# Placement of the second-layernorm variance activations in the ScalarE instruction stream (attention loop and its tail)

A Trainium2 kernel in raw Bass, reviewed for correctness before it was run.

## The reference

~~~python
import numpy as np
import jax
import jax.numpy as jnp
def _softmax(x, axis=-1):
    return jax.nn.softmax(x, axis=axis)
def _gelu(x):
    return jax.nn.gelu(x, approximate=True)
def _silu(x):
    return jax.nn.silu(x)
def _sigmoid(x):
    return jax.nn.sigmoid(x)
def _layernorm(x, axis=-1, eps=1e-05):
    m = jnp.mean(x, axis=axis, keepdims=True)
    v = jnp.var(x, axis=axis, keepdims=True)
    return (x - m) / jnp.sqrt(v + eps)
def _scatter_add(tgt, idx, src, axis=0):
    return tgt.at[idx].add(src)
def _segment_sum(src, seg, n):
    return jax.ops.segment_sum(src, seg, n)
kernel_name = 'mk_flamingo_gated_d1_seqx_r8_4a3878'
def setup_inputs(seed: int=0):
    np.random.seed(seed)
    _w = jnp.asarray
    def _rec_inputs():
        import jax
        import jax.numpy as jnp
        _rk = jax.random.key(seed)
        x = -0.0002928 + 1 * jax.random.normal(jax.random.fold_in(_rk, 1), (16, 128, 128), jnp.float32)
        _lenS = 128 - jax.random.randint(jax.random.fold_in(_rk, 7), (16,), 0, max(1, 128 // 4) + 1, jnp.int32)
        _lenS2 = 128 - jax.random.randint(jax.random.fold_in(_rk, 8), (16,), 0, max(1, 128 // 4) + 1, jnp.int32)
        _ctx_1024P = jax.random.normal(jax.random.fold_in(_rk, 11), (16, 16, 128), jnp.float32)
        _ctx_1024c = jax.random.dirichlet(jax.random.fold_in(_rk, 511), 0.3 * jnp.ones((16,), jnp.float32), (16, 128))
        _ctx_1024t = jnp.einsum('bsk,bkd->bsd', _ctx_1024c, _ctx_1024P)
        _ctx_1024t = _ctx_1024t * jax.lax.rsqrt(jnp.mean(jnp.square(_ctx_1024t)) + 1e-12) * 0.953939
        ctx_1024 = -1.39393e-06 + 0.999914 * (_ctx_1024t + 0.3 * jax.random.normal(jax.random.fold_in(_rk, 611), (16, 128, 128), jnp.float32))
        _g = jax.random.normal(jax.random.fold_in(_rk, 9001), (2, 1), jnp.float32)
        _g = jnp.sign(_g) * jnp.maximum(jnp.abs(_g), 1.0) + (_g == 0) * 1.0
        g_xattn = _g[0]
        g_ffn = _g[1]
        return (x, ctx_1024, g_xattn, g_ffn)
    x, ctx_1024, g_xattn, g_ffn = _rec_inputs()
    def _L0_xattn_setup():
        import jax, jax.numpy as jnp
        import numpy as np
        D = 128
        H = 16
        HD = D // H
        SCALE = float(np.sqrt(HD))
        key = jax.random.key(seed)
        ks = jax.random.split(key, 12)
        B, T = (2, 256)
        std = 1.0 / np.sqrt(D)
        return {'query': jax.random.normal(ks[0], (B, T, D), jnp.float32), 'key_': jax.random.normal(ks[1], (B, T, D), jnp.float32), 'value': jax.random.normal(ks[2], (B, T, D), jnp.float32), 'Wq': jax.random.normal(ks[3], (D, D), jnp.float32) * std, 'bq': jax.random.normal(ks[4], (D,), jnp.float32) * std, 'Wk': jax.random.normal(ks[5], (D, D), jnp.float32) * std, 'bk': jax.random.normal(ks[6], (D,), jnp.float32) * std, 'Wv': jax.random.normal(ks[7], (D, D), jnp.float32) * std, 'bv': jax.random.normal(ks[8], (D,), jnp.float32) * std, 'Wo': jax.random.normal(ks[9], (D, D), jnp.float32) * std, 'bo': jax.random.normal(ks[10], (D,), jnp.float32) * std}
    _L0_xattn_all = _L0_xattn_setup()
    _L0_xattn_in = {k: v for k, v in _L0_xattn_all.items() if k in ('Wq', 'bq', 'Wk', 'bk', 'Wv', 'bv', 'Wo', 'bo')}
    del _L0_xattn_all
    def _L0_ffn_setup():
        import jax, jax.numpy as jnp
        import numpy as np
        B, S, D, E, K = (4, 256, 128, 8, 2)
        H = 4 * D
        key = jax.random.key(seed)
        ks = jax.random.split(key, 4)
        sc = lambda n: 1.0 / np.sqrt(n)
        return {'x': jax.random.normal(ks[0], (B, S, D), jnp.float32), 'gate_w': jax.random.normal(ks[1], (D, E), jnp.float32) * sc(D), 'gate_b': jnp.zeros((E,), jnp.float32), 'w1': jax.random.normal(ks[2], (E, D, H), jnp.float32) * sc(D), 'b1': jnp.zeros((E, H), jnp.float32), 'w2': jax.random.normal(ks[3], (E, H, D), jnp.float32) * sc(H), 'b2': jnp.zeros((E, D), jnp.float32)}
    _L0_ffn_all = _L0_ffn_setup()
    _L0_ffn_in = {k: v for k, v in _L0_ffn_all.items() if k in ('gate_w', 'gate_b', 'w1', 'b1', 'w2', 'b2')}
    del _L0_ffn_all
    return {'x': x, 'ctx_1024': ctx_1024, 'g_xattn': g_xattn, 'g_ffn': g_ffn, 'L0_xattn_Wq': _L0_xattn_in['Wq'], 'L0_xattn_bq': _L0_xattn_in['bq'], 'L0_xattn_Wk': _L0_xattn_in['Wk'], 'L0_xattn_bk': _L0_xattn_in['bk'], 'L0_xattn_Wv': _L0_xattn_in['Wv'], 'L0_xattn_bv': _L0_xattn_in['bv'], 'L0_xattn_Wo': _L0_xattn_in['Wo'], 'L0_xattn_bo': _L0_xattn_in['bo'], 'L0_ffn_gate_w': _L0_ffn_in['gate_w'], 'L0_ffn_gate_b': _L0_ffn_in['gate_b'], 'L0_ffn_w1': _L0_ffn_in['w1'], 'L0_ffn_b1': _L0_ffn_in['b1'], 'L0_ffn_w2': _L0_ffn_in['w2'], 'L0_ffn_b2': _L0_ffn_in['b2']}
def reference(x, ctx_1024, g_xattn, g_ffn, L0_xattn_Wq, L0_xattn_bq, L0_xattn_Wk, L0_xattn_bk, L0_xattn_Wv, L0_xattn_bv, L0_xattn_Wo, L0_xattn_bo, L0_ffn_gate_w, L0_ffn_gate_b, L0_ffn_w1, L0_ffn_b1, L0_ffn_w2, L0_ffn_b2):
    import jax
    import jax.numpy as jnp
    def _L0_xattn_ref(query, key_, value, Wq, bq, Wk, bk, Wv, bv, Wo, bo):
        import jax, jax.numpy as jnp
        import numpy as np
        D = 128
        H = 16
        HD = D // H
        SCALE = float(np.sqrt(HD))
        B, Tq, _ = query.shape
        Q = (query @ Wq.T + bq).reshape(B, Tq, H, HD).transpose(0, 2, 1, 3)
        K = (key_ @ Wk.T + bk).reshape(B, -1, H, HD).transpose(0, 2, 1, 3)
        V = (value @ Wv.T + bv).reshape(B, -1, H, HD).transpose(0, 2, 1, 3)
        scores = jnp.einsum('bhqd,bhkd->bhqk', Q, K) / SCALE
        attn = jax.nn.softmax(scores, axis=-1)
        ctx = jnp.einsum('bhqk,bhkd->bhqd', attn, V)
        ctx = ctx.transpose(0, 2, 1, 3).reshape(B, Tq, D)
        return ctx @ Wo.T + bo
    def _L0_ffn_ref(x, gate_w, gate_b, w1, b1, w2, b2):
        import jax, jax.numpy as jnp
        import numpy as np
        B, S, D, E, K = (4, 256, 128, 8, 2)
        H = 4 * D
        Bx, Sx, Dx = x.shape
        n_exp = w1.shape[0]
        logits = jnp.einsum('bsd,de->bse', x, gate_w) + gate_b
        scores = jax.nn.softmax(logits, axis=-1)
        topk_s, topk_i = jax.lax.top_k(scores, K)
        onehot = jax.nn.one_hot(topk_i, n_exp, dtype=scores.dtype)
        dispatch = jnp.einsum('bske,bsk->bse', onehot, topk_s)
        xf = x.reshape(-1, Dx)
        wf = dispatch.reshape(-1, n_exp)
        out = jnp.zeros_like(xf)
        for i in range(n_exp):
            wi = wf[:, i:i + 1]
            h = jax.nn.relu(xf * wi @ w1[i] + b1[i])
            y = h @ w2[i] + b2[i]
            out = jnp.where(wi > 0, y, out)
        return out.reshape(Bx, Sx, Dx)
    x = x + jnp.tanh(g_xattn[0]) * _L0_xattn_ref(_layernorm(x, axis=-1), ctx_1024, ctx_1024, L0_xattn_Wq, L0_xattn_bq, L0_xattn_Wk, L0_xattn_bk, L0_xattn_Wv, L0_xattn_bv, L0_xattn_Wo, L0_xattn_bo)
    x = x + jnp.tanh(g_ffn[0]) * _L0_ffn_ref(_layernorm(x, axis=-1), L0_ffn_gate_w, L0_ffn_gate_b, L0_ffn_w1, L0_ffn_b1, L0_ffn_w2, L0_ffn_b2)
    return x
_drawn_inputs = setup_inputs
def setup_inputs(seed=0):
    import zlib
    import numpy as np
    out = dict(_drawn_inputs(seed))
    spreads = {'L0_ffn_gate_b': (0.0, 0.1), 'L0_ffn_b1': (0.0, 0.1), 'L0_ffn_b2': (0.0, 0.1)}
    factors = {}
    for name, (base, spread) in spreads.items():
        noise = np.random.default_rng([zlib.crc32(name.encode()), seed]).standard_normal(out[name].shape)
        drawn = base * np.exp(spread * noise) if base else spread * noise
        out[name] = jnp.asarray(drawn.astype(out[name].dtype))
    for name, factor in factors.items():
        out[name] = (out[name] * factor).astype(out[name].dtype)
    return out
~~~

## The kernel before

This version passed the check below.

Parts that the change does not touch are left out, as marked.

~~~python
import numpy as np
import concourse.bass as bass
from concourse import mybir
from contextlib import ExitStack
SEQS, QLEN, D = 16, 128, 128
HEADS, HD = 16, 8
EXPERTS, HID = 8, 512
TOKENS = SEQS * QLEN
P = 128
CHUNK = 4
CT = CHUNK * QLEN
CHUNKS = SEQS // CHUNK
PAIRS = HEADS // 2
TERMS = 6
SLOTS = 8
HALVES = 2
ROWS = 64
RING = 2
NPART = 3
VW = HD + 1
VZ = 2 * VW
HC = HID // P
CAP = TOKENS + P
TILES = TOKENS // P + EXPERTS - 1
MEAN_AT = D + EXPERTS
XW = MEAN_AT + 1
RW = 144
SCALE_AT, SHIFT_AT, TOKEN_AT = XW, XW + 1, XW + 2
WROW = HID + HC * D + HC
WARM = 10
EPS = 1e-5
EXP_LEAST = -87.33654475
GROUP = CHUNK
GROUPS = SEQS // GROUP
EARLY = -(-((SEQS - GROUP) * QLEN - EXPERTS * (P - 1)) // P)
LATE = TILES - EARLY
FIRST_PACK = (("wk", D), ("bk", 1), ("wq", D), ("bq", 1), ("ident", P), ("bv", 1))
VALUE_PACK = (("wv", D),)
LATE_PACK = (("wo", D), ("wog", EXPERTS + 1), ("gate_w", EXPERTS), ("centre", P), ("wo_rows", D), ("bo_col", 1),
             ("expert_no", EXPERTS), ("region", EXPERTS), ("upto", EXPERTS * EXPERTS), ("tiles_no", TILES),
             ("token_no", SEQS), ("row_no", 1), ("spare", RW))
HALF_PACK = (("identb", P), ("before", P))
ROW_PACK = (("bo", D), ("bog", EXPERTS + 1), ("gate_b", EXPERTS), ("gates", 2))
TERM_PARTS = {"q": (0, 1, 2, 0, 1, 0), "k": (0, 0, 0, 1, 1, 2)}
def build(nc, io):
    fp32, bf16 = mybir.dt.float32, mybir.dt.bfloat16
    i32, u32 = mybir.dt.int32, mybir.dt.uint32
    ALU, ACT, AX = mybir.AluOpType, mybir.ActivationFunctionType, mybir.AxisListType
    ds = bass.ds
    rows_dram = nc.dram_tensor("rows_dram", [EXPERTS * CAP + P, RW], fp32, kind="Internal").ap()
    with ExitStack() as ctx:
        def sb(name, shape, dt=fp32):
            return ctx.enter_context(nc.sbuf_tensor(name, shape, dt))
        def sem(name):
            return ctx.enter_context(nc.semaphore(name))
# ... lines 56 to 121 left out
        R, LOADS, FETCH = 6, 12, 4
        FLYING, HELD = 2, 3
# ... lines 124 to 137 left out
        pairs = [ctx.enter_context(nc.psum_tensor(f"pair{i}", [P, 2 * CT], fp32)) for i in range(3)]
        act_bank, dve_bank = (ctx.enter_context(nc.psum_tensor(f"bank{i}", [P, CT], fp32)) for i in (6, 7))
# ... lines 140 to 210 left out
        ALL_STACK = 16 * TERMS
        LAG_MT, LAG_S2, LAG_PV, LAG_HT = 1, 3, 4, 5
        ACT_ROWS = 2
        DVE_MOMENTS = (11, 14, 15)
        FRONT_K, FRONT_Q, FRONT_G = {2: 2, 6: 3}, {3: 2, 7: 3}, {4: 2, 8: 3}
        ROUTE, PLACE = {9: 0, 13: 1}, {11: 0, 15: 1}
        def items(n):
            return [n - lag if 0 <= n - lag < SEQS else None for lag in (0, LAG_MT, LAG_S2, LAG_PV, LAG_HT)]
        def pair_uses():
            for n in range(SEQS):
# ... lines 221 to 260 left out
        def _(sp):
# ... lines 262 to 269 left out
            def fill(n, c, k):
                if k == 0:
                    sp.wait_ge(s_high[n], c + 1)
                elif k == 1 and c == 0:
                    sp.wait_ge(s_mid[n], 1)
                else:
# ... lines 276 to 333 left out
        def _(pool):
            order = Order(pool, s_pool)
            G = nc.gpsimd
# ... lines 337 to 339 left out
            G.memset(vall[:, :, :, VZ + VW + HD:2 * VZ], 1.0)
            G.memset(vall[:, :, :, HD:VW], 1.0).then_inc(s_vzero, 1)
            def powers(c):
                pool.wait_ge(s_veps, c + 1)
                G.tensor_tensor(rstd[:, chunk(c)], veps[:, chunk(c)], power[:, chunk(c)], ALU.pow).then_inc(s_rstd, 1)
                pool.wait_ge(s_rstd, c + 1)
                order.after(G.tensor_tensor(shift[:, chunk(c)], mv[:, chunk(c), 0], rstd[:, chunk(c)], ALU.mult))
                order.after(G.tensor_scalar(shift[:, chunk(c)], shift[:, chunk(c)], -1.0, 0.0, ALU.mult, ALU.add))
                G.tensor_tensor(std[:, chunk(c)], veps[:, chunk(c)], rstd[:, chunk(c)], ALU.mult).then_inc(s_shift1, 1)
            def normalise(c):
                wait(pool, s_xt, c - RING + 1)
                for b in range(CHUNK):
                    at = c * CHUNK + b
                    ins = G.tensor_scalar(xn[c % RING][:, b, :], x[:, at, 0:D], rstd[:, at:at + 1], shift[:, at:at + 1],
                                          ALU.mult, ALU.add)
                ins.then_inc(s_xn["pool"], 1)
            def lower_parts(n, c):
                pool.wait_ge(s_rest[n], c + 1)
                if c >= RING:
                    pool.wait_ge(s_stack[n][c - RING], ALL_STACK)
                order.after(G.tensor_copy(part[n][c % RING][:, 1, :], rest[n][c % RING][:, :]))
                G.tensor_tensor(part[n][c % RING][:, 2, :], rest[n][c % RING][:, :], part[n][c % RING][:, 1, :], ALU.subtract)\
                 .then_inc(s_low[n], 1)
            def add_bias(c):
                if c == 0:
                    pool.wait_ge(s_gates, 1)
                    pool.wait_ge(s_wog, 1)
                    order.after(G.tensor_tensor(box, box, gates[:, 0:1].to_broadcast([P, XW]), ALU.mult))
                pool.wait_ge(s_xg, c + 1)
                G.tensor_tensor(x[:, chunk(c), :], x[:, chunk(c), :], box.unsqueeze(1).to_broadcast([P, CHUNK, XW]), ALU.add)\
                 .then_inc(s_xb, 1)
            def powers2(g):
                pool.wait_ge(s_veps2, g + 1)
                G.tensor_tensor(rstd2[:, group(g)], veps2[:, group(g)], power[:, group(g)], ALU.pow).then_inc(s_rstd2, 1)
            def scatter(seqs):
                for t in seqs:
                    pool.wait_ge(s_routed, t // GROUP + 1)
                    if t < SEQS - GROUP:
                        wait(pool, s_scat[t % FLYING], 16 * (t // FLYING))
                    pool.indirect_dma_start(rows_dram, bass.IndirectOffsetOnAxis(ap=rowpos[:, t:t + 1], axis=0),
                                            routed[:, t, :], None).then_inc(s_scat[t % FLYING] if t < SEQS - GROUP else s_scat_last, 16)
            def split_max(n):
                pool.wait_ge(s_mx, HALVES * (n + 1))
                wait(pool, s_mt, n - 1)
                order.after(G.tensor_copy(nmax[n % 2][:, :, 0, :], smax[n % 2][:, :, :]))
                G.tensor_tensor(nmax[n % 2][:, :, 1, :], smax[n % 2][:, :, :], nmax[n % 2][:, :, 0, :], ALU.subtract)\
                 .then_inc(s_nm, 1)
            def gate_b2():
                pool.wait_ge(s_b2, 16)
                G.tensor_scalar(b2g[:, :, :].rearrange("p e d -> p (e d)"), b2g[:, :, :].rearrange("p e d -> p (e d)"),
                                gates[:, 1:2], 0.0, ALU.mult, ALU.add).then_inc(s_b2g, 1)
            powers(0)
            powers(1)
            normalise(1)
            lower_parts("k", 1)
            powers(2)
            lower_parts("q", 1)
            split_max(0)
            powers(3)
            split_max(1)
            normalise(2)
            split_max(2)
            add_bias(0)
            split_max(3)
            lower_parts("k", 2)
            split_max(4)
            lower_parts("q", 2)
            split_max(5)
            normalise(3)
            split_max(6)
            add_bias(1)
            split_max(7)
            lower_parts("k", 3)
            split_max(8)
            lower_parts("q", 3)
            powers2(0)
            split_max(9)
            add_bias(2)
            split_max(10)
            add_bias(3)
            split_max(11)
            split_max(12)
            scatter((0,))
            powers2(1)
            split_max(13)
            scatter((1,))
            pool.wait_ge(s_mx, HALVES * 14 + 1)
            scatter((2,))
            split_max(14)
            scatter((3,))
            split_max(15)
            gate_b2()
            scatter((4,))
            powers2(2)
            scatter((5, 6, 7, 8, 9, 10))
            powers2(3)
            scatter((11, 12, 13, 14, 15))
            def find_tokens(t):
                if t == EARLY:
                    pool.wait_ge(s_again, 1)
                pool.wait_ge(s_tile[t % LOADS], 16 * (t // LOADS + 1))
                G.tensor_tensor(token[:, t:t + 1], rows[t][:, TOKEN_AT:TOKEN_AT + 1].bitcast(i32), again[:, t:t + 1], ALU.add)\
                 .then_inc(s_token, 1)
            def add_b2(t):
                e = pool.value_load(tab[0:1, t:t + 1], min_val=0, max_val=EXPERTS - 1)
                pool.wait_ge(s_tile[t % LOADS], 16 * (t // LOADS + 1))
                G.tensor_tensor(result[t], rows[t][:, 0:D], b2g[:, ds(e, 1), :].rearrange("p a d -> p (a d)"), ALU.add)                 .then_inc(s_xb2_early, 1)
            pool.wait_ge(s_taba, 1)
            pool.wait_ge(s_b2g, 1)
            for t in range(EARLY):
                add_b2(t)
            find_tokens(0)
            for t in range(TILES):
                if t + 1 < TILES:
                    find_tokens(t + 1)
                pool.wait_ge(s_token, t + 1)
                pool.wait_ge(s_res, t + 1)
                wait(pool, s_out[t % FLYING], 16 * (t // FLYING))
                pool.indirect_dma_start(io["out"], bass.IndirectOffsetOnAxis(ap=token[:, t:t + 1].bitcast(u32), axis=0), result[t], None,
                                        bounds_check=TOKENS - 1, oob_is_err=False).then_inc(s_out[t % FLYING], 16)
        @block.scalar
        def _(act):
            A = nc.scalar.activation
            act.dma_start(packs["first"][:, :], io["first"]).then_inc(s_first, 16)
            act.dma_start(ctxT[:, 0:CT], io["ctxT"][:, 0:CT]).then_inc(s_cin[0], 16)
            act.wait_ge(s_ones, 1)
            A(junk[:, :], onesb[:, 0:1], ACT.Exp)
            act.dma_start(packs["value"][:, :], io["value"]).then_inc(s_wv, 16)
            act.dma_start(packs["late"][:, :], io["late"]).then_inc(s_late, 16)
            act.dma_start(packs["row"][:, :], io["row"].to_broadcast([P, packs["row"].shape[1]])).then_inc(s_row, 16)
            act.dma_start(packs["half"][:, :], io["half"]).then_inc(s_half, 16)
            act.wait_ge(s_first, 16)
            def high(n, c):
                act.wait_ge(s_proj[n], c + 1)
                if c >= RING:
                    act.wait_ge(s_stack[n][c - RING], ALL_STACK)
                A(part[n][c % RING][:, 0, :], front_bank(n, c), ACT.Identity, bias=bk if n == "k" else bq)\
                    .then_inc(s_high[n], 1)
            def middle(n):
                act.wait_ge(s_rest[n], 1)
                A(part[n][0][:, 1, :], rest[n][0][:, :], ACT.Copy).then_inc(s_mid[n], 1)
            def turn_out(c):
                act.wait_ge(s_xt, c + 1)
                wait(act, s_xg, c - RING + 1)
                A(xnT[c % RING][:, :], turned_bank(c), ACT.Copy).then_inc(s_xtc, 1)
            def values(c):
                act.wait_ge(s_v, c + 1)
                for r in range(2):
                    at = r * (VZ + VW)
                    ins = A(vall[:, chunk(c), :, at:at + HD].rearrange("p b j d -> p (b j) d"),
                            value_bank(c).rearrange("p (m r d) -> p m r d", r=2, d=HD)[:, :, r, :], ACT.Copy)
                ins.then_inc(s_vc, 1)
            high("k", 0)
            act.wait_ge(s_shift1, 1)
            act.wait_ge(s_xin[0], 16)
            A(xn[0][:, 3, :], x[:, 3, 0:D], ACT.Identity, bias=shift[:, 3:4], scale=rstd[:, 3:4]).then_inc(s_xn["act"], 1)
            middle("k")
            turn_out(0)
            high("q", 0)
            middle("q")
            high("k", 1)
            act.wait_ge(s_vzero, 1)
            values(0)
            act.wait_ge(s_row, 16)
            A(gates[:, :], gate_in, ACT.Tanh).then_inc(s_gates, 1)
            turn_out(1)
            high("q", 1)
            values(1)
            act.wait_ge(s_late, 16)
            act.wait_ge(s_vc, 2)
            A(act_bank[:, :].rearrange("p (k d) -> p k d", d=P), spare[:, 0:P].unsqueeze(1).to_broadcast([P, CHUNK, P]), ACT.Copy)\
                .then_inc(s_azero, 1)
            def exponent(s, t):
                if t == 0:
                    wait(act, s_pv, s - 1)
                act.wait_ge(s_s2, HALVES * s + t + 1)
                A(probs[s % 2][:, t].rearrange("p h g q -> p (h g q)"), pairs[home["shifted", s, t]][:, :], ACT.Exp,
                  scale=HD ** -0.5).then_inc(s_exp, 1)
            def gate_exp(g):
                act.wait_ge(s_shift, g + 1)
                A(escore[:, group(g), :], shifted[:, group(g), :], ACT.Exp).then_inc(s_gexp, 1)
            def copy_max(m, turned=max_turned):
                wait(act, s_mrow[m % 4], 16 * (m // 4))
                if m >= 2:
                    act.wait_ge(s_mrow[(m - 2) % 4], 16 * ((m - 2) // 4 + 1))
                A(nmaxT[m % 2][:, :], turned, ACT.Copy).then_inc(s_mtc, 1)
            def copy_sums(v, out=pv_out):
                wait(act, s_ott, v - 1)
                A(oT[v % 2][:, :, :], out, ACT.Copy).then_inc(s_ot, 1)
            def variance(j):
                act.wait_ge(s_x1, j + 1)
                A(unread[:, :], routed[:, j, 0:D], ACT.Square, scale=D ** -0.5, bias=routed[:, j, MEAN_AT:MEAN_AT + 1],
                  accum_out=mv2[:, j, 1:2]).then_inc(s_var2, 1)
            def copy_heads(h, turned=heads_turned):
                wait(act, s_wo, h)
                A(headsT[:, :], turned, ACT.Identity, bias=bv).then_inc(s_htc, 1)
            for n in range(SEQS):
                q, m, s, v, h = items(n)
                if s is not None:
                    exponent(s, 0)
                if v is not None:
                    act.wait_ge(s_pv, v + 1)
                if m is not None:
                    act.wait_ge(s_mt, m + 1)
                if h is not None:
                    act.wait_ge(s_ht, h + 1)
                if v is not None:
                    copy_sums(v)
                if h is not None:
                    copy_heads(h)
                if m is not None:
                    copy_max(m)
                if m is not None and m < ACT_ROWS:
                    c, u = seq_of(m)
                    act.wait_ge(s_mtc, m + 1)
                    act.dma_start(qst[6:P:32, c, :, u], nmaxT[m % 2][:, :]).then_inc(s_mrow[m % 4], 16)
                if n - 1 in ROUTE:
                    gate_exp(ROUTE[n - 1])
                if n > LAG_HT:
                    variance(n - LAG_HT - 1)
                if s is not None:
                    exponent(s, 1)
                if n in FRONT_K:
                    high("k", FRONT_K[n])
                    turn_out(FRONT_K[n])
                if n in FRONT_Q:
                    high("q", FRONT_Q[n])
                    values(FRONT_Q[n])
            exponent(13, 0)
            act.wait_ge(s_ht, 12)
            act.wait_ge(s_mt, 16)
            copy_max(15, late_max)
            copy_heads(11, late_heads)
            exponent(13, 1)
            variance(10)
            act.wait_ge(s_pv, 13)
            copy_sums(12)
            exponent(14, 0)
            exponent(14, 1)
            act.wait_ge(s_pv, 14)
            copy_sums(13)
            exponent(15, 0)
            act.wait_ge(s_ht, 13)
            copy_heads(12, late_heads)
            exponent(15, 1)
            gate_exp(2)
            act.wait_ge(s_pv, 15)
            copy_sums(14)
            act.wait_ge(s_ht, 14)
            copy_heads(13, late_heads)
            act.wait_ge(s_pv, 16)
            copy_sums(15, late_sums)
            variance(12)
            act.wait_ge(s_ht, 15)
            copy_heads(14, late_heads)
            act.wait_ge(s_ht, 16)
            copy_heads(15, last_heads)
            variance(13)
            def copy_w1(t):
                e = act.value_load(tab[0:1, t:t + 1], min_val=0, max_val=EXPERTS - 1)
                A(w1cur[t % R], wexp[:, ds(e, 1), HC * D:WROW].rearrange("p a w -> p (a w)"), ACT.Copy).then_inc(s_w1, 1)
            def scale_rows(t):
                act.wait_ge(s_tile[t % LOADS], 16 * (t // LOADS + 1))
                wait(act, s_tt, t - R + 1)
                A(scaled[t % R], rows[t][:, 0:D], ACT.Identity, bias=rows[t][:, SHIFT_AT:SHIFT_AT + 1],
                  scale=rows[t][:, SCALE_AT:SCALE_AT + 1]).then_inc(s_z, 1)
            def turn_rows(t):
                act.wait_ge(s_tt, t + 1)
                wait(act, s_up, t - R + 1)
                A(rowsT[t % R], bank[0][:, 0:P], ACT.Copy).then_inc(s_ttc, 1)
            def relu(t):
                act.wait_ge(s_up, t + 1)
                wait(act, s_down, t - R + 1)
                for c in range(HC if t < EARLY else HC - 1):
                    ins = A(hidT[t % R][:, c, :], bank[1 + t % 2][:, c * P:(c + 1) * P], ACT.Relu,
                            bias=w1cur[t % R][:, HID + c:HID + c + 1])
                ins.then_inc(s_ra, 1)
            gate_exp(GROUPS - 1)
            act.wait_ge(s_early_e, 1)
            act.wait_ge(s_wexp, 16 * EXPERTS)
            for t in range(EARLY):
                copy_w1(t)
            scale_rows(0)
            for t in range(TILES + 1):
                if t + 1 < TILES and t + 1 != EARLY:
                    scale_rows(t + 1)
                if t < TILES:
                    turn_rows(t)
                if t > 0:
                    relu(t - 1)
                if t + 1 == EARLY:
                    scale_rows(t + 1)
        @block.vector
        def _(dve):
            order = Order(dve, s_chain)
            V = nc.vector
            V.memset(onesb[:, :], 1.0).then_inc(s_ones, 1)
            V.memset(qst[:, 0].rearrange("p g t -> p (g t)").bitcast(fp32), 0.0).then_inc(s_clear["q"], 1)
            for g in range(GROUPS):
                V.memset(chosenb[g][:, GROUP, :], 0.0)
            V.memset(done[:, EXPERTS:EXPERTS + 1], 0.0)
            V.memset(gwc[:, EXPERTS:EXPERTS + 1], -D ** -1.5)
            V.memset(again[:, 0:EARLY], 0)
            V.memset(limit[:, EXPERTS:EXPERTS + 1], float(EXPERTS * CAP + P))
            V.memset(routed[:, :, SCALE_AT:RW], 0.0)
            def first_stats(c):
                dve.wait_ge(s_xin[c], 16)
                for b in range(c * CHUNK, (c + 1) * CHUNK):
                    ins = V.bn_stats(stats[:, b, :], x[:, b, 0:D])
                order.after(ins)
                for b in range(c * CHUNK, (c + 1) * CHUNK):
                    ins = V.bn_aggr(mv[:, b, :], stats[:, b, :])
                order.after(ins)
                V.tensor_scalar(veps[:, chunk(c)], mv[:, chunk(c), 1], EPS, None, ALU.add).then_inc(s_veps, 1)
            def take_rest(n, c):
                dve.wait_ge(s_high[n], c + 1)
                wait(dve, s_low[n], c - RING + 1)
                V.scalar_tensor_tensor(out=rest[n][c % RING][:, :], in0=front_bank(n, c), scalar=bk if n == "k" else bq,
                                       in1=part[n][c % RING][:, 0, :], op0=ALU.add, op1=ALU.subtract).then_inc(s_rest[n], 1)
            def low_part(n):
                dve.wait_ge(s_mid[n], 1)
                V.tensor_tensor(part[n][0][:, 2, :], rest[n][0][:, :], part[n][0][:, 1, :], ALU.subtract).then_inc(s_low[n], 1)
            def x_gate(c, where):
                V.tensor_tensor(x[:, chunk(c), D:MEAN_AT], where.rearrange("p (t e) -> p t e", e=EXPERTS),
                                std[:, chunk(c)].unsqueeze(2).to_broadcast([P, CHUNK, EXPERTS]), ALU.mult).then_inc(s_xg, 1)
            first_stats(0)
            dve.wait_ge(s_rstd, 1)
            for b in range(CHUNK - 1):
                ins = V.tensor_scalar(xn[0][:, b, :], x[:, b, 0:D], mv[:, b, 0:1], rstd[:, b:b + 1], ALU.subtract, ALU.mult)
            ins.then_inc(s_xn["dve"], 1)
            take_rest("k", 0)
            first_stats(1)
            low_part("k")
            dve.wait_ge(s_gwp, 1)
            V.tensor_copy(gwc[:, 0:EXPERTS], bank[7][:, 0:EXPERTS]).then_inc(s_gwc, 1)
            take_rest("q", 0)
            low_part("q")
            take_rest("k", 1)
            first_stats(2)
            dve.wait_ge(s_late, 16)
            V.tensor_copy(routed[:, :, TOKEN_AT].bitcast(i32), token_no.bitcast(i32))
            first_stats(3)
            V.tensor_scalar(x[:, :, MEAN_AT], mv[:, :, 0], -D ** -0.5, None, ALU.mult)
            take_rest("q", 1)
            def first_gates():
                dve.wait_ge(s_gox, 1)
                V.tensor_copy(wog, bank[7][:, 8:8 + EXPERTS + 1])
                dve.wait_ge(s_row, 16)
                V.tensor_copy(bog, bank[7][:, 24:24 + EXPERTS + 1]).then_inc(s_wog, 1)
                dve.wait_ge(s_shift1, 2)
                x_gate(0, bank[7][:, 64:96])
                x_gate(1, bank[7][:, 96:128])
                dve.wait_ge(s_gates, 1)
            def by_head(out):
                return out.rearrange("p (j w) -> p j w", w=32)[:, :, 0:VZ].rearrange("p j (r d) -> p j r d", r=2)
            def maxima(q, t):
                if t == 0:
                    wait(dve, s_nm, q - 1)
                dve.wait_ge(s_s1, HALVES * q + t + 1)
                V.reduce_max(smax[q % 2][:, :, CHUNK * t:CHUNK * (t + 1)],
                             pairs[home["score", q, t]][:, :].rearrange("p (h g k) -> p h g k", h=2, g=CHUNK), axis=AX.X)\
                    .then_inc(s_mx, 1)
            def moments(j):
                dve.wait_ge(s_x1, j + 1)
                V.bn_stats(stats2[:, j, :], routed[:, j, 0:D]).then_inc(s_st2, 1)
            def gather_moments(j):
                dve.wait_ge(s_st2, DVE_MOMENTS.index(j) + 1)
                V.bn_aggr(mv2[:, j, :], stats2[:, j, :]).then_inc(s_ag2, 1)
            def second_veps(g):
                by_dve = len([k for k in DVE_MOMENTS if k < GROUP * (g + 1)])
                wait(dve, s_ag2, by_dve)
                dve.wait_ge(s_var2, GROUP * (g + 1) - by_dve)
                V.tensor_scalar(veps2[:, group(g)], mv2[:, group(g), 1], EPS, None, ALU.add).then_inc(s_veps2, 1)
            GE = [P, GROUP, EXPERTS]
            def wide(a):
                return a.unsqueeze(2).to_broadcast(GE)
            def all_rows(a):
                return a.unsqueeze(1).to_broadcast(GE)
            def scale_logits(g):
                dve.wait_ge(s_rstd2, g + 1)
                of = group(g)
                order.mark(V.tensor_tensor(logit[:, of, :], routed[:, of, D:MEAN_AT], wide(rstd2[:, of]), ALU.mult), "logit")
            def bias_logits(g):
                of = group(g)
                order.need("logit")
                order.mark(V.tensor_tensor(logit[:, of, :], logit[:, of, :], all_rows(gate_b), ALU.add), "logit")
            def sort_logits(g):
                order.need("logit")
                for t in range(g * GROUP, (g + 1) * GROUP):
                    ins = V.max(top[:, t, :], logit[:, t, :])
                order.mark(ins, "top")
            def shift_logits(g):
                of = group(g)
                order.need("top")
                V.tensor_tensor(shifted[:, of, :], top[:, of, :], top[:, of, 0:1].to_broadcast(GE), ALU.subtract)\
                 .then_inc(s_shift, 1)
            def find_experts(g):
                order.need("top")
                for t in range(g * GROUP, (g + 1) * GROUP):
                    ins = V.max_index(found[:, t, :], top[:, t, :], logit[:, t, :])
                order.mark(ins, "found")
            def how_far_apart(g):
                of = group(g)
                order.need("found")
                order.mark(V.tensor_tensor(apart[:, of], found[:, of, 1], found[:, of, 0], ALU.subtract), "apart")
            def take_lead(g):
                of = group(g)
                dve.wait_ge(s_shift, g + 1)
                order.need("apart")
                order.mark(V.scalar_tensor_tensor(out=lead[:, of], in0=shifted[:, of, 1], scalar=EXP_LEAST, in1=apart[:, of],
                                                  op0=ALU.is_gt, op1=ALU.mult), "lead")
            def pick_later(g):
                of = group(g)
                order.need("lead")
                order.mark(V.scalar_tensor_tensor(out=pickno[:, of], in0=lead[:, of], scalar=0.0, in1=found[:, of, 0],
                                                  op0=ALU.max, op1=ALU.add), "pick")
            def mark_choice(g):
                order.need("pick")
                V.tensor_tensor(chosenb[g][:, 0:GROUP, :], all_rows(expert_no), wide(pickno[:, group(g)]), ALU.is_equal)\
                 .then_inc(s_oh, 1)
            def sum_scores(g):
                of = group(g)
                dve.wait_ge(s_gexp, g + 1)
                V.reduce_sum(esum[:, of], escore[:, of, :], axis=AX.X)
                V.scalar_tensor_tensor(out=w_a[:, of], in0=lead[:, of], scalar=0.0, in1=escore[:, of, 1],
                                       op0=ALU.is_gt, op1=ALU.mult)
                order.mark(V.scalar_tensor_tensor(out=w_b[:, of], in0=lead[:, of], scalar=0.0, in1=escore[:, of, 0],
                                                  op0=ALU.is_le, op1=ALU.mult), "sums")
            def invert_sums(g):
                of = group(g)
# ... lines 770 to 898 left out
            for n in range(SEQS):
                q, m, s, v, h = items(n)
                g0, g1, g2, g3 = (ROUTE.get(n - k) for k in range(4))
                maxima(q, 0)
                if g0 is not None:
# ... lines 904 to 1077 left out
            AHEAD = 2
# ... lines 1079 to 1097 left out
        def _(pe):
            M, T = nc.tensor.matmul, nc.tensor.transpose
# ... lines 1100 to 1167 left out
            def scores(q, t):
                c, u = seq_of(q)
                if q % CHUNK == 0 and t == 0:
                    for n in "kq":
                        pe.wait_ge(s_stack[n][c], ALL_STACK)
# ... lines 1173 to 1221 left out
            for n in range(SEQS):
# ... lines 1223 to 1226 left out
                if m is not None or v is not None or h is not None:
# ... lines 1228 to 1230 left out
                    wait(pe, s_mtc, n - LAG_MT)
                    wait(pe, s_htc, n - LAG_HT)
                if v is not None:
                    weigh_values(v)
# ... lines 1235 to 1257 left out
                if v is not None or h is not None or n in FRONT_G or n in PLACE:
                    pe.wait_ge(s_vc, 2)
                    wait(pe, s_norm, n - LAG_PV)
                    wait(pe, s_x1, n - LAG_HT)
                    wait(pe, s_xg, len([k for k in FRONT_G if k < n]) + 2)
                    wait(pe, s_base, len([k for k in PLACE if k < n]))
# ... lines 1264 to 1348 left out
def kernel(x, ctx_1024, g_xattn, g_ffn, L0_xattn_Wq, L0_xattn_bq, L0_xattn_Wk, L0_xattn_bk, L0_xattn_Wv, L0_xattn_bv,
# ... lines 1350 to 1364 left out
    values = {
# ... lines 1366 to 1372 left out
        "expert_no": np.tile(e.astype(f), (P, 1)), "region": np.tile((e * CAP + P).astype(f), (P, 1)),
        "upto": np.tile((e[None, :] <= e[:, None]).astype(f).reshape(1, -1), (P, 1)),
        "tiles_no": np.tile(np.arange(TILES, dtype=f), (P, 1)),
# ... lines 1376 to 1388 left out
    for name, v in arrays.items():
        v = np.ascontiguousarray(v)
        feed[f"in_{name}"] = v
        io[name] = nc.dram_tensor(f"in_{name}", v.shape, mybir.dt.from_np(v.dtype), kind="ExternalInput").ap()
    io["out"] = nc.dram_tensor("out", [TOKENS, D], mybir.dt.float32, kind="ExternalOutput").ap()
# ... lines 1394 to 1397 left out
~~~

## The change

The ScalarE stream computes the second layernorm's variance for most sequences with a `Square` activation and `accum_out`. The change takes these activations out of the stretch between the PSUM copies and `exponent(s, 1)`. It runs each one an iteration later, right after `exponent(s, 0)`, where ScalarE would otherwise wait for `s_pv`, `s_mt` and `s_ht`. The last sequence of each of the first two routing groups keeps its old place so that routing is not delayed, and the one left over at the loop's end moves to the tail after `exponent(13, 0)`.

~~~diff
--- before.py
+++ after.py
@@ -536,8 +536,10 @@
             for n in range(SEQS):
                 q, m, s, v, h = items(n)
                 if s is not None:
                     exponent(s, 0)
+                if n >= LAG_HT + 2 and n - 1 not in ROUTE:
+                    variance(n - LAG_HT - 2)
                 if v is not None:
                     act.wait_ge(s_pv, v + 1)
                 if m is not None:
                     act.wait_ge(s_mt, m + 1)
@@ -554,9 +556,9 @@
                     act.wait_ge(s_mtc, m + 1)
                     act.dma_start(qst[6:P:32, c, :, u], nmaxT[m % 2][:, :]).then_inc(s_mrow[m % 4], 16)
                 if n - 1 in ROUTE:
                     gate_exp(ROUTE[n - 1])
-                if n > LAG_HT:
+                if n in ROUTE:
                     variance(n - LAG_HT - 1)
                 if s is not None:
                     exponent(s, 1)
                 if n in FRONT_K:
@@ -565,8 +567,9 @@
                 if n in FRONT_Q:
                     high("q", FRONT_Q[n])
                     values(FRONT_Q[n])
             exponent(13, 0)
+            variance(9)
             act.wait_ge(s_ht, 12)
             act.wait_ge(s_mt, 16)
             copy_max(15, late_max)
             copy_heads(11, late_heads)
~~~

## The check

The check is the build for the chip, then a run in the instruction-level simulator with its race detector on. The run must end, and the outputs must be finite and agree with the reference within bounds. The ways it can end:

A. it passes
B. a data race: two accesses to the same memory (SBUF, PSUM or DRAM) that nothing orders, a PSUM bank conflict among them
C. a semaphore race: a wait that different increments can meet, or an increment or clear that is not ordered with a wait and can change what the wait sees
D. deadlock or hang: instructions wait on each other for ever, whether the build finds the cycle, the simulator stops, or the run times out
E. NaN or inf turns up in an output or on the way
F. wrong values: finite, but they differ from the reference by more than the check allows
G. a read of memory that was never written or still holds another tile's data, or an access out of bounds
H. the build refuses the kernel: no space, an operand or instruction that the hardware rules do not allow, or a check of the builder such as low-precision accumulation
I. the chip stops the program with an error

## The review, before the run

**Coverage of sequences.** The old loop ran `variance(n - 6)` for n = 6..15, which is j = 0..9. The tail then ran 10, 12 and 13, while `DVE_MOMENTS = (11, 14, 15)` covers the rest.

In the new loop the first site fires for n >= 7 except n = 10 and n = 14, because `ROUTE` has keys 9 and 13:
- n = 7, 8, 9 give j = 0, 1, 2.
- n = 11, 12, 13 give j = 4, 5, 6.
- n = 15 gives j = 8.

The second site, `if n in ROUTE: variance(n - LAG_HT - 1)`, gives j = 3 at n = 9 and j = 7 at n = 13. The tail adds j = 9. The order is 0..10, 12, 13, with each index once and the same total of 13 increments of `s_var2`.

**Consumers of `s_var2`.** The consumer shown is `second_veps(g)`, which waits for `GROUP * (g + 1) - by_dve`, that is 4, 8, 11 and 13. The count means "all of these j are done" only if ScalarE issues them in ascending order, and it does. Count 4 comes from `variance(3)` at n = 9 and count 8 from `variance(7)` at n = 13, both at their old program position. Counts 11 and 13 come from `variance(10)` and `variance(13)`, whose tail lines are untouched. No threshold moves past a ScalarE wait that depends on it: `gate_exp(0)` at n = 10, `gate_exp(1)` at n = 14 and `gate_exp(2)` in the tail still follow the variances they need.

**Deadlock through `s_x1`.** `variance(j)` waits for `s_x1 >= j + 1`. Every moved call now stands later in ScalarE's stream than before. At iteration n it asks for n - 6, which the old program already demanded in iteration n - 1. Moving a wait later adds no cycle. Moving its signal later could add one only through a consumer of an intermediate count, and none of the shown waits uses one. `variance(9)` now follows `exponent(13, 0)`, which needs `s_s2 >= 27` and `s_pv >= 12`. Neither shows any dependence on the tenth increment of `s_var2`.

**Orderings that the old wait gave as a side effect.** ScalarE learns of `s_x1` later, so the operations it passes were checked:
- `exponent(s, 1)` and the next `exponent(s, 0)` read pairs guarded by `s_s2`. They write `probs[s % 2]`, guarded by `wait(act, s_pv, s - 1)`.
- `high` waits for `s_proj` and, for the ring, `s_stack`.
- `turn_out` waits for `s_xt` and `s_xg`. `values` waits for `s_v`.
- `copy_sums`, `copy_heads` and `copy_max` have their own waits on `s_ott`, `s_wo` and `s_mrow`, with producer waits before them.

None of these borrowed protection from `s_x1`. The late copies, such as `copy_max(15, late_max)`, still come after `variance(9)`.

**Memory touched.** The inputs are `routed[:, j, 0:D]` and `routed[:, j, MEAN_AT:MEAN_AT + 1]`, in a slice per sequence, so no ring reuse threatens the later read. The output `mv2[:, j, 1:2]` is private to j, and VectorE's `bn_aggr` writes only other j. The scale and shift columns are different bytes of `routed`.

`unread` is overwritten by successive activations of one engine and never consumed. The old tail already did this between `variance(12)` and `variance(13)` with no semaphore tying the two together.

**PSUM.** The Trainium skill's PSUM page says that two engines on one bank and quadrant collide, even read against read. The variance inputs and accumulator are not PSUM data. The declaration of `unread` is not shown, but an activation target in `act_bank` would already have met TensorE's next writes in the passing version.

**Numerics and legality.** The instruction, operands, scale and bias are unchanged. There is no new allocation, dtype or shape.

**Least trusted place.** The split conditions around n = 9, 10, 13, 14 and the loop's end deserve the least trust, since a skipped or doubled j would shift the count. Enumeration closes this. What remains is a possible hidden waiter on `s_var2` in the omitted VectorE lines.

A 95%, B 2%, C 0.5%, D 1.5%, E 0.2%, F 0.4%, G 0.2%, H 0.1%, I 0.1%.

Forecast: A

## The result

The version failed with a data race.

~~~text
RaceCondition: Single-core race (core 0)
WRITE(unread) without proper synchronization with prior op WRITE(unread) which is Activation instruction #67, but this WRITE is only synchronized with Activation instructions through #65.
Prior Instruction I-1218 : ACT Activation wait:S[x1_ready]>=3 out=[dt.float32@unread_set:[[128, 128], [1, 128]], dt.float32@mv2_set+5:[[32, 128], [1, 1]]] in=[dt.float32@routed_set+288:[[2304, 128], [1, 128]], dt.float32@routed_set+424:[[2304, 128], [1, 1]], 0.08838834764831845, 0] func=ActivationFunctionType.Square  update:S[x1_variance_by_act]++1
Current Instruction I-1230 : ACT Activation wait:S[x1_ready]>=4 out=[dt.float32@unread_set:[[128, 128], [1, 128]], dt.float32@mv2_set+7:[[32, 128], [1, 1]]] in=[dt.float32@routed_set+432:[[2304, 128], [1, 128]], dt.float32@routed_set+568:[[2304, 128], [1, 1]], 0.08838834764831845, 0] func=ActivationFunctionType.Square  update:S[x1_variance_by_act]++1
~~~

## The repair

A later version passed the same check. Against the failing version:

~~~diff
--- before.py
+++ after.py
@@ -522,18 +522,19 @@
                 wait(act, s_mrow[m % 4], 16 * (m // 4))
                 if m >= 2:
                     act.wait_ge(s_mrow[(m - 2) % 4], 16 * ((m - 2) // 4 + 1))
                 A(nmaxT[m % 2][:, :], turned, ACT.Copy).then_inc(s_mtc, 1)
             def copy_sums(v, out=pv_out):
                 wait(act, s_ott, v - 1)
                 A(oT[v % 2][:, :, :], out, ACT.Copy).then_inc(s_ot, 1)
             def variance(j):
                 act.wait_ge(s_x1, j + 1)
+                wait(act, s_var2, j - len([k for k in DVE_MOMENTS if k < j]))
                 A(unread[:, :], routed[:, j, 0:D], ACT.Square, scale=D ** -0.5, bias=routed[:, j, MEAN_AT:MEAN_AT + 1],
                   accum_out=mv2[:, j, 1:2]).then_inc(s_var2, 1)
             def copy_heads(h, turned=heads_turned):
                 wait(act, s_wo, h)
                 A(headsT[:, :], turned, ACT.Identity, bias=bv).then_inc(s_htc, 1)
             for n in range(SEQS):
                 q, m, s, v, h = items(n)
                 if s is not None:
                     exponent(s, 0)
~~~

## Why

**The two writes.** The message names two `Square` activations, both writing all of `unread`. Each puts its sum in `mv2[:, j, 1:2]`, which is element 2j + 1. `mv2_set+5` with `x1_ready >= 3` is therefore `variance(2)`, and `mv2_set+7` with `x1_ready >= 4` is `variance(3)`.

**Where they stand now.** Both fall in trip n = 9, where s = 6, v = 5, m = 8 and h = 4. The new `if n >= LAG_HT + 2 and n - 1 not in ROUTE:` fires because 8 is not a key of `ROUTE`, and gives j = 9 - 7 = 2. The new `if n in ROUTE:` fires because 9 is a key, and gives j = 9 - 6 = 3. ScalarE's order in the trip is `exponent(6, 0)`, `variance(2)`, the three waits, `copy_sums(5)`, `copy_heads(4)`, `copy_max(8)`, `variance(3)`.

**What ScalarE has learnt between them.** With no drain instruction in the printed stream, it can learn that its own `variance(2)` has finished only from a semaphore raised by that activation or a later ScalarE activation, or by something that depends on one of them. The waits in between reach back as follows:
- `act.wait_ge(s_pv, v + 1)` asks for 6. Weighing sequence 5 needs both halves of its `probs`, so it proves `exponent(5, 1)`, the last activation of trip 8.
- `s_x1 >= 4` rests on `copy_heads(3)`, `s_mt >= 9` on `copy_max(7)` (by `wait(pe, s_mtc, n - LAG_MT)`), and `s_ht >= 5` on `copy_sums(4)`. All three are in trip 8.
- The waits in the copies concern buffers filled in trip 8 or before.

All of these lie before `variance(2)`. The numbers agree. Counting ScalarE's listing from one, `variance(2)` is the 59th activation. Six opening `dma_start`s and two under `m < ACT_ROWS` precede it, which makes it #67. `exponent(6, 0)` is then #66 and `exponent(5, 1)` is #65, exactly where the tool says knowledge ends.

**Why the earlier version passed.** `variance(2)` then ran in trip 8, before `exponent(5, 1)`. The same `s_pv >= 6` in trip 9 therefore covered it by the time `variance(3)` ran. The change moved `variance(2)` past the last instruction that this wait proves, and left `variance(3)` where it was.

**The repair.** One line is added: `wait(act, s_var2, j - len([k for k in DVE_MOMENTS if k < j]))`. The count is the number of ScalarE variances before j:
- For j = 3 it is 3, so `variance(0)` to `variance(2)` are done.
- For j = 12 it is 11, and for j = 13 it is 12, since 11 belongs to VectorE.

`s_var2` is raised by the activation itself, so the wait is a true completion order and cures the race as long as the calls stay in ascending order of j. It cannot block for ever, because every increment it needs comes earlier in the same stream. The diff has no other line, and the new placement stays.

**What is not settled.** Trip 13 pairs `variance(6)` and `variance(7)` in the same way and would presumably be reported too; this was not run. The tool did not name the pairs (0, 1) and (1, 2). The PE lines that would show what orders them are left out. A separate scratch tile for each variance should also remove the conflict; this was not run.

## On a chip

Probably only the checker objects: no printed line reads `unread`, and each variance keeps its result in its own column of `mv2`, so either order of the two writes leaves the same output. This rests on the printed code alone. Nothing shown tests back-to-back `accum_out` activations on a chip.

## The review in hindsight

The review gave B 2%. It reached the right buffer and dismissed it: "`unread` is overwritten by successive activations of one engine and never consumed." That answers whether wrong data could reach the output, not whether the two writes are ordered.

The precedent it then used was false: "The old tail already did this between `variance(12)` and `variance(13)` with no semaphore tying the two together." `copy_heads(15, last_heads)` stands between them and waits `wait(act, s_wo, h)` with h = 15. That needs PE to have consumed the result of `copy_heads(14, late_heads)`, which ScalarE issues after `variance(12)`.

The section on side-effect orderings checked the operations that the variances moved past, but not the moved write of `unread` against the next write of it. The review's enumeration already put j = 2 and j = 3 both at n = 9. Asking which wait between them proves `variance(2)` done would have led to `act.wait_ge(s_pv, v + 1)`, which stops at `exponent(5, 1)`. The counts of `s_var2`, the coverage of j and the absence of deadlock were checked correctly.

## What to carry to other kernels

When instructions are moved within one engine's stream, list every buffer they write, discarded outputs included, and find the wait that proves the previous write to it finished, both before the moved instruction and before the next one that writes the buffer, even if that one did not move. Being on the same engine, or having other instructions in between, did not count for this checker. Such an order often comes from a wait meant for another buffer, and it reaches back only to a definite instruction, so check whether the moved one has slid past it. A shared scratch tile is safer with an explicit wait on its writer's own completion count, as the repair has.
